# A change to a kernel

A Trainium2 kernel in Tile. Each change is traced through the code before it is run; then its result is given, and at the end why.

## The kernel

This version passes the check below. Parts that the changes do not touch are left out, as marked.

~~~python
from contextlib import ExitStack
from types import SimpleNamespace
import concourse.bass as bass
import concourse.tile as tile
from concourse import mybir
from concourse._compat import with_exitstack
from concourse.masks import make_identity, make_lower_triangular, make_upper_triangular
F32 = mybir.dt.float32
BF16 = mybir.dt.bfloat16
I32 = mybir.dt.int32
AF = mybir.ActivationFunctionType
ALU = mybir.AluOpType
# ... lines 13 to 15 left out
P = 128
B = 4
L = 1024
T = B * L
D = 256
C = D // P
W = 512
NBLK = T // W
BPI = L // W
NT = T // P
TPI = L // P
TPB = W // P
EPS = 1e-5
NH = 4
HD = 64
NXBC = 4
DCONV = 4
NSE = 64
E = 8
HID = 1024
NHC = HID // P
TW = 256
SUB = TW // P
NE = NT - TPI
EARLY = (2 * NE * P - E * (TW - 1)) // TW
TILES = (2 * T + E * (TW - 1)) // TW - EARLY
FIRM = 2 * T // TW + E // 2 - EARLY
G = 16
AWAY = 1024.0
NMOE = C * HID + NHC * D + NHC + D
NG = 3
# ... lines 47 to 53 stand in the diff
ROWS = {
    "dt_bias": 4, "A_log": 4, "Dp": 4, "g_b": 1, "theta_b": 1, "phi_b": 1,
    "bv": 256, "bg": 8, "b_v": 256, "b_lstm": 768,
}
NCOL = sum(COLS.values())
NROW = sum(ROWS.values())
IN_ORDER = {
    mybir.EngineType.PE, mybir.EngineType.DVE, mybir.EngineType.Activation, mybir.EngineType.Pool
}
NW = {"w_l0": 260 + 512 + 256 + 64, "w_l2": 768 + 8, "w_l3": 768, "w_u": 768, "w_v": 768}
ZDT = D + NH
def _bc(ap, axis, n):
    a = ap.unsqueeze(axis)
    shape = list(a.shape)
    shape[axis] = n
    return a.to_broadcast(shape)
def _setup(s):
# ... lines 71 to 73 left out
    rows = s.const.tile([P, NROW], F32, name="rows")
    nc.scalar.dma_start(rows, s.d["rows"].to_broadcast([P, NROW]))
    s.col, s.row = {}, {}
    for held, sizes, src in ((s.col, COLS, cols), (s.row, ROWS, rows)):
        at = 0
        for name, n in sizes.items():
            held[name] = src[:, at : at + n]
            at += n
    s.ident = s.const.tile([P, P], F32, name="ident")
    make_identity(nc, s.ident)
    s.upper = s.const.tile([P, P], F32, name="upper")
    make_upper_triangular(nc, s.upper, diag=True)
    s.lower = s.const.tile([P, P], F32, name="lower")
    make_lower_triangular(nc, s.lower, diag=False)
# ... lines 88 to 92 left out
    s.power = s.const.tile([P, TPI], F32, name="power")
# ... lines 94 to 96 left out
    s.acc = s.dram.tile([T + P, D], F32, name="acc")
    zero = s.const.tile([P, D + 2], F32, name="zero")
    nc.gpsimd.memset(zero, 0.0)
    for v in (s.xn, s.acc):
# ... lines 101 to 113 left out
def _normalise(s, pool, dst, src, mv):
    _scaled(s, dst, src, mv, _rstd(s, pool, mv))
# ... lines 116 to 121 left out
def _scaled(s, dst, src, mv, rstd):
    for j in range(dst.shape[1]):
        s.nc.vector.tensor_scalar(
            dst[:, j, :], src[:, j, :], mv[:, j, 0:1], rstd[:, j : j + 1],
            ALU.subtract, ALU.mult,
        )
def _turn(s, p, src, k):
    for j in range(src.shape[1]):
        s.nc.tensor.transpose(p[:, j, :], src[:, j, bass.ts(k, P)], s.ident)
def _layer0_and_1(s):
    nc, tc = s.nc, s.tc
    off = DCONV - 1
    with ExitStack() as ctx:
        keep = ctx.enter_context(tc.tile_pool(name="l0_keep", bufs=1))
        w = keep.tile([P, C, NW["w_l0"]], F32, name="w_l0")
# ... lines 137 to 150 stand in the diff
            zs=[keep.tile([P, TPI, D], F32, name=f"zs{b}") for b in range(B)],
            dtr=keep.tile([P, NT, NH], F32, name="dtr"),
            ss=keep.tile([P, NT], F32, name="ss"),
# ... lines 154 to 178 stand in the diff
        one = ctx.enter_context(tc.tile_pool(name="proj_one", bufs=1))
        pool = ctx.enter_context(tc.tile_pool(name="proj", bufs=2))
        ps = ctx.enter_context(tc.tile_pool(name="proj_ps", bufs=3, space=PSUM))
        turner = one.tile([P, C, 3 + P], F32, name="turner")
        for k in range(C):
# ... lines 184 to 189 stand in the diff
            x = pool.tile([P, C, W], F32, name="x", bufs=3)
            for k in range(C):
                nc.sync.dma_start(x[:, k, :], s.d["x"][b, k * P : (k + 1) * P, t0 : t0 + W])
            for j in range(TPB):
                n = i * TPB + j
                p = ps.tile([P, C, 3 + P], F32, name="p_x", bufs=2)
                for k in range(C):
                    nc.tensor.matmul(
                        p[:, k, :], x[:, k, bass.ts(j, P)], turner[:, k, :], start=True, stop=True
                    )
                nc.scalar.copy(s.rows[:, n, :].rearrange("p (k q) -> p k q", k=C), p[:, :, 3:])
                nc.vector.tensor_copy(v.of_x[:, n], p[:, :, :3])
            at = slice(i * TPB, (i + 1) * TPB)
            held[i] = _moments(s, pool, lambda j: s.rows[:, i * TPB + j, :], TPB)
            un = pool.tile([P, TPB, D], F32, name="un")
            _normalise(s, pool, un, s.rows[:, at, :], held[i])
            nc.gpsimd.tensor_add(s.rows[:, at, :], s.rows[:, at, :], _bc(v.beta, 1, TPB))
            held[i] = un
        def turn(i):
            u = pool.tile([P, C, W], F32, name="u")
            for k in range(C):
                p = ps.tile([P, W], F32, name="p_w", bufs=4)
                _turn(s, p.rearrange("p (j t) -> p j t", t=P), held[i], k)
                nc.scalar.activation(
                    u[:, k, :], p, AF.Identity,
                    bias=s.col["norm_b"][:, k : k + 1], scale=s.col["norm_g"][:, k : k + 1],
                )
            held[i] = u
        def project(i):
            u = held.pop(i)
            b, t0 = divmod(i * W, L)
            for j in range(TPB):
                n = t0 // P + j
                p = ps.tile([P, ZDT], F32, name="p_z", bufs=2)
                for k in range(C):
                    nc.tensor.matmul(
                        p, u[:, k, bass.ts(j, P)], v.w_zdt[:, k, :], start=k == 0, stop=k == C - 1
                    )
                nc.scalar.activation(v.zs[b][:, n, :], p[:, :D], AF.Silu)
                nc.vector.tensor_add(v.dtr[:, b * TPI + n, :], p[:, D:], s.row["dt_bias"])
            for m in range(NXBC):
                p = ps.tile([P, W], F32, name="p_w", bufs=4)
                for k in range(C):
                    nc.tensor.matmul(
                        p, v.w_xbc[:, k, bass.ts(m, P)], u[:, k, :], start=k == 0, stop=k == C - 1
                    )
# ... lines 236 to 253 stand in the diff
        for i in range(NBLK):
            if i + 2 < NBLK:
                load(i + 2)
            if i + 1 < NBLK:
                turn(i + 1)
# ... lines 259 to 266 stand in the diff
    dt = keep.tile(shape, F32, name="dt")
    a = keep.tile(shape, F32, name="a")
    head = keep.tile(shape, F32, name="head")
    total = keep.tile(shape, F32, name="total")
    tail = keep.tile(shape, F32, name="tail")
    e = pool.tile(shape, F32, name="e", bufs=1)
    nc.vector.scalar_tensor_tensor(e, dtr, -1.0, dtr, ALU.mult, ALU.max)
    nc.scalar.activation(e, e, AF.Exp, scale=-1.0)
    e1 = pool.tile(shape, F32, name="e1", bufs=1)
    nc.vector.tensor_scalar_add(e1, e, 1.0)
    num = pool.tile(shape, F32, name="num", bufs=1)
    nc.scalar.activation(num, e1, AF.Ln)
    none = pool.tile(shape, F32, name="none", bufs=1)
    nc.vector.tensor_single_scalar(none, e1, 1.0, ALU.is_equal)
    nc.vector.tensor_add(num, num, none)
    den = pool.tile(shape, F32, name="den", bufs=1)
    nc.vector.scalar_tensor_tensor(den, e1, -1.0, none, ALU.add, ALU.add)
    nc.vector.reciprocal(den, den)
    nc.vector.tensor_mul(num, num, den)
    nc.vector.tensor_mul(num, num, e)
    nc.vector.scalar_tensor_tensor(dt, dtr, 0.0, num, ALU.max, ALU.add)
    na = pool.tile([P, NH], F32, name="na")
    nc.scalar.activation(na, s.row["A_log"], AF.Exp)
    nc.vector.scalar_tensor_tensor(a, dt, -1.0, _bc(na, 1, NT), ALU.mult, ALU.mult)
    flat = a.rearrange("p n h -> p (n h)")
    for mat, dst in ((s.upper, head), (s.ones, total), (s.lower, tail)):
        p = ps.tile([P, ZDT], F32, name="p_z", bufs=2)[:, : NT * NH]
        nc.tensor.matmul(p, mat, flat, start=True, stop=True)
# ... lines 295 to 360 stand in the diff
        for j in range(TPB):
            n = i * TPB + j
            nc.vector.tensor_scalar_mul(diag[:, j, :], s.ident, rstd[:, n : n + 1])
        for k in range(C):
            p = small(P, W)
            for j in range(TPB):
                nc.tensor.matmul(
                    p[:, bass.ts(j, P)], v.zs[b][:, i * TPB + j, bass.ts(k, P)], diag[:, j, :],
                    start=True, stop=True,
                )
            nc.scalar.activation(
                yT[:, k, bass.ts(i, W)], p, AF.Identity, accum_out=part[:, k, i : i + 1]
# ... lines 373 to 416 stand in the diff
        pool = ctx.enter_context(tc.tile_pool(name="l1", bufs=1))
        ps = ctx.enter_context(tc.tile_pool(name="l1_ps", bufs=1, space=PSUM))
        def new(name, *shape):
            return pool.tile([P, *shape], F32, name=name)
        w2, wg = new("w2", C), new("wg", C)
        nc.gpsimd.tensor_mul(w2, s.col["w_w"], s.col["w_w"])
        nc.gpsimd.tensor_mul(wg, s.col["w_w"], s.col["bn_gamma"])
        all3 = new("all3", NT, 3)
        nc.vector.tensor_add(all3, v.of_x[:, :, 0, :], v.of_x[:, :, 1, :])
        nc.vector.tensor_add(all3, all3, v.of_y)
        g = new("g", NT)
        nc.vector.tensor_scalar(g, all3[:, :, 2], s.row["g_b"], 1.0 / L, ALU.add, ALU.mult)
        prod = new("prod", NT)
        nc.vector.scalar_tensor_tensor(
            prod, all3[:, :, 1], s.row["phi_b"], g, ALU.add, ALU.mult
        )
        dot = new("dot", B)
        nc.vector.tensor_reduce(dot, prod.rearrange("p (b n) -> p b n", b=B), AX.X, ALU.add)
# ... lines 435 to 437 left out
        nc.vector.scalar_tensor_tensor(
            y.rearrange("p (b n) -> p b n", b=B),
            all3[:, :, 0].rearrange("p (b n) -> p b n", b=B), s.row["theta_b"],
            _bc(dots, 2, TPI), ALU.add, ALU.mult,
        )
        def total(name, values):
            p = ps.tile([P, 1], F32, name=name)
            nc.tensor.matmul(p, s.ones, values, start=True, stop=True)
            mean = new(f"{name}_mean", 1)
            nc.vector.tensor_scalar_mul(mean, p, 1.0 / T)
            return mean
        part = new("part", 1)
        nc.vector.tensor_reduce(part, y, AX.X, ALU.add)
        mean = total("sum", part)
        nc.vector.tensor_scalar(y, y, mean, None, ALU.subtract)
        square = new("square", NT)
        part2 = new("part2", 1)
        nc.vector.scalar_tensor_tensor(square, y, 1.0, y, ALU.mult, ALU.mult, accum_out=part2)
        var = total("sum2", part2)
        scale = new("scale", C)
        nc.vector.tensor_scalar(scale, w2, var, EPS, ALU.mult, ALU.add)
        nc.gpsimd.tensor_tensor(scale, scale, s.power[:, :C], ALU.pow)
        nc.gpsimd.tensor_mul(scale, scale, wg)
        p = ps.tile([P, D], F32, name="p_row")
        for k in range(C):
            diag = new(f"diag{k}", P)
            nc.vector.tensor_scalar_mul(diag, s.ident, scale[:, k : k + 1])
            nc.tensor.matmul(p[:, bass.ts(k, P)], s.ones, diag, start=True, stop=True)
        s.l1_row = s.const.tile([P, D], F32, name="l1_row")
        nc.vector.tensor_copy(s.l1_row, p)
def _layer2_attention(s):
# ... lines 469 to 472 left out
    scale = D**-0.5
    own = s.choice = ExitStack()
    mine = own.enter_context(tc.tile_pool(name="choice", bufs=2))
    one = own.enter_context(tc.tile_pool(name="choice_ps", bufs=1, space=PSUM))
    with ExitStack() as ctx:
        keep = ctx.enter_context(tc.tile_pool(name="l2_keep", bufs=1))
        pool = ctx.enter_context(tc.tile_pool(name="l2", bufs=2))
        ps = ctx.enter_context(tc.tile_pool(name="l2_ps", bufs=2, space=PSUM))
        def wide():
            return ps.tile([P, W], F32, name="p_w", bufs=3)
        def slim():
            return wide()[:, :D]
        def single():
            return one.tile([P, W], F32, name="p_one")
        m_qk = keep.tile([P, C, D], F32, name="m_qk")
        b_qk = keep.tile([P, C], F32, name="b_qk")
        for m in range(C):
            p = slim()
            for k in range(C):
                nc.tensor.matmul(
                    p, wq[:, k, bass.ts(m, P)], wk[:, k, :], start=k == 0, stop=k == C - 1
                )
            nc.scalar.copy(m_qk[:, m, :], p)
            p = slim()
            for k in range(C):
                nc.tensor.matmul(
                    p[:, :1], wk[:, k, bass.ts(m, P)], s.col["bq"][:, k : k + 1],
# ... lines 500 to 502 left out
        def front(b):
            v = SimpleNamespace(
                u=pool.tile([P, C, L], F32, name="u"), q=pool.tile([P, C, L], F32, name="q"),
                v=pool.tile([P, TPI, D], F32, name="v"),
            )
            un = {}
            def norm(i, parts=1):
                n = b * TPI + i * TPB
                un[i] = pool.tile([P, TPB, D], F32, name="un")
                for lo in range(0, TPB, TPB // parts):
                    at = slice(lo, lo + TPB // parts)
                    mine = s.rows[:, n + at.start : n + at.stop, :]
                    for j in range(TPB // parts):
                        m = n + lo + j
                        nc.vector.scalar_tensor_tensor(
                            mine[:, j, :], s.l1_row, s.l1_y[:, m : m + 1], mine[:, j, :],
                            ALU.mult, ALU.add,
                        )
                    mv = _moments(s, pool, lambda j: mine[:, j, :], TPB // parts)
                    _normalise(s, pool, un[i][:, at, :], mine, mv)
            def turn(i):
                for k in range(C):
                    p = wide()
                    _turn(s, p.rearrange("p (j t) -> p j t", t=P), un[i], k)
                    dst = v.u[:, k, bass.ts(i, W)]
                    if k % 2:
                        nc.vector.tensor_copy(dst, p)
                    else:
                        nc.scalar.copy(dst, p)
            def query(i):
                for m in range(C):
                    p = wide()
                    for k in range(C):
                        nc.tensor.matmul(
                            p, m_qk[:, k, bass.ts(m, P)], v.u[:, k, bass.ts(i, W)],
# ... lines 538 to 556 left out
        def give(first, last, pool=mine, wide=wide):
# ... lines 558 to 562 left out
            held = {}
            def moments(lo, hi):
                mine = s.rows[:, lo:hi, :]
# ... lines 566 to 606 left out
        def scores(g):
# ... lines 608 to 620 left out
            total = pool.tile([P, 1], F32, name="total", bufs=4)
            nc.scalar.activation(
                pr, p.rearrange("p h w -> p (h w)"), AF.Exp, bias=top, scale=scale,
                accum_out=total,
# ... lines 625 to 627 left out
        def turned(pr):
            prT = pool.tile([P, TPI, P], F32, name="prT")
            for h in range(BPI):
# ... lines 631 to 635 left out
                dst = prT[:, h * TPB : (h + 1) * TPB, :].rearrange("p n t -> p (n t)")
# ... lines 637 to 654 left out
        now, before = scores(0), None
# ... lines 656 to 679 left out
        s.last = [lambda f=f: f() for f in give(NT - TPB, NT, wide=single)]
# ... lines 681 to 685 left out
        ps = ctx.enter_context(tc.tile_pool(name="moe_ps", bufs=2, space=PSUM))
# ... lines 687 to 743 left out
def _of_picks(s, pool, name, values, n):
    nc, v = s.nc, s.plan
    small = pool.tile([P, E], BF16, name=f"{name}_e")
    nc.vector.tensor_copy(small, values)
    mine = pool.tile([P, 2 * n, E], BF16, name="mine", bufs=1)
# ... lines 749 to 834 left out
def _table(s, pool, p_t, tab):
# ... lines 836 to 841 left out
    for g in range(2 * n // G):
# ... lines 843 to 847 left out
        right = pool.tile([P, G, 2, h], BF16, name="right")
# ... lines 849 to 863 left out
    row = pool.tile([P, h], F32, name="row", bufs=1)
# ... lines 865 to 873 left out
    v.left = pool.tile([P, NT, 2, P], BF16, name="left")
    v.before = pool.tile([P, NT + 1, E], F32, name="before")
# ... lines 876 to 885 left out
            ("rows", [tiles * SUB], I32), ("second", [tiles * SUB, 2], F32),
# ... lines 887 to 902 left out
def _fetch(s, pool):
# ... lines 904 to 915 left out
    def rows(tab, i):
# ... lines 917 to 924 left out
    f.weights, f.rows, f.at = weights, rows, at
# ... lines 926 to 931 left out
def _expert_tiles(s, pool, ps, tiles, aside=None):
# ... lines 933 to 944 left out
    for i, (tab, number) in enumerate(tiles):
        wt, mine = f.held.pop(0), f.got.pop(0)
# ... lines 947 to 966 left out
        for j in range(SUB):
# ... lines 968 to 974 left out
            tc.keep_in_program_order(
                nc.vector.scalar_tensor_tensor(
                    gate[:, :2], mine[j][:, D:], 1.0, tab.second[:, n, :], ALU.mult, ALU.mult,
                    accum_out=gate[:, 2:],
# ... lines 979 to 987 left out
def _layer3_attention(s):
# ... lines 989 to 991 left out
    with ExitStack() as ctx:
        u, a, lam, b_q = s.u, s.a, s.lam, s.b_q
        keep = ctx.enter_context(tc.tile_pool(name="l3_keep", bufs=1))
# ... lines 995 to 999 left out
        with ExitStack() as body:
            pool = body.enter_context(tc.tile_pool(name="l3", bufs=2))
            ps = body.enter_context(tc.tile_pool(name="l3_ps", bufs=2, space=PSUM))
            def front(b):
                un = pool.tile([P, TPI, D], F32, name="un")
                mine = s.rows[:, b * TPI : (b + 1) * TPI, :]
                for i in range(BPI):
# ... lines 1007 to 1011 left out
                    for k in range(C):
                        p = ps.tile([P, W], F32, name="p_w")
                        _turn(s, p.rearrange("p (j t) -> p j t", t=P), un[:, at, :], k)
                        dst = u[:, k, b * L + i * W : b * L + (i + 1) * W]
# ... lines 1016 to 1020 left out
                total = pool.tile([P, C], F32, name="total")
                for m in range(C):
# ... lines 1023 to 1032 left out
                    nc.scalar.activation(
                        key[:, m, :], p.rearrange("p i w -> p (i w)"), AF.Exp, bias=top,
                        accum_out=total[:, m : m + 1],
# ... lines 1036 to 1038 left out
            def back(b, un, key, total):
                kt = pool.tile([P, TPI, D], F32, name="kt")
                for n in range(0, TPI, 2):
# ... lines 1042 to 1047 left out
                    dst = kt[:, n : n + 2, :].rearrange("p n d -> p (n d)")
# ... lines 1049 to 1072 left out
            for _ in range(4):
                nc.tensor.matmul(p[:, :D], s.ident, s.rows[:, 0, :], start=True, stop=True)
            held = front(0)
            for b in range(B):
                after = front(b + 1) if b + 1 < B else None
                back(*held)
                held = after
        pool = ctx.enter_context(tc.tile_pool(name="l3_bn", bufs=2))
        ps = ctx.enter_context(tc.tile_pool(name="l3_bn_ps", bufs=2, space=PSUM))
        with tc.manual_schedule(engines=IN_ORDER):
            _layer3_first(s, pool, ps, bn, wq, wqT)
def _layer3_first(s, pool, ps, bn, wq, wqT):
# ... lines 1085 to 1087 left out
    for m in range(C):
        p = ps.tile([P, W], F32, name="p_w")
        for k in range(C):
            nc.tensor.matmul(
                p.rearrange("p (b t) -> p b t", b=B), wqT[:, k, bass.ts(m, P)],
# ... lines 1093 to 1095 left out
        nc.scalar.activation(
            q[:, m].rearrange("p b t -> p (b t)"), p, AF.Identity,
            bias=s.col["b_q"][:, m : m + 1],
        )
    p = ps.tile([P, W], F32, name="p_w")
    for _ in range(3):
        nc.tensor.matmul(p, s.ident, u[:, 0, :W], start=True, stop=True)
# ... lines 1103 to 1105 left out
    scale = pool.tile([P, C], F32, name="bn_scale", bufs=1)
    nc.gpsimd.tensor_scalar_add(scale, mv[:, :, 1], EPS)
    nc.gpsimd.tensor_tensor(scale, scale, s.power[:, :C], ALU.pow)
    nc.gpsimd.tensor_mul(scale, scale, s.col["gamma"])
    def matrices(b, ms):
        def mm(p):
            for i, m in enumerate(ms):
                for k in range(C):
                    nc.tensor.matmul(
                        p[:, bass.ts(i, D)], wq[:, k, bass.ts(m, P)], lam[:, k, b, :],
                        start=k == 0, stop=k == C - 1,
                    )
        def out(p):
            nc.scalar.copy(
# ... lines 1120 to 1123 left out
    def bias(b):
# ... lines 1125 to 1129 left out
        def out(p):
            nc.scalar.copy(s.bias[:, b, :], p[:, :D])
        return mm, out
    mine = s.rows.rearrange("p (b i) d -> p i b d", b=B)[:, 0]
# ... lines 1134 to 1143 left out
    def scaled(b):
        for m in range(C):
            v = lam[:, m, b, :]
            nc.vector.tensor_scalar(
                v, v, mv[:, m, 0:1], scale[:, m : m + 1], ALU.subtract, ALU.mult
            )
            nc.scalar.activation(v, v, AF.Identity, bias=s.col["beta"][:, m : m + 1])
    def added(b):
        nc.vector.tensor_add(mine[:, b, :], mine[:, b, :], p_u[b // 2][:, b % 2, :])
        stats = pool.tile([P, nc.vector.BN_STATS_DIM], F32, name="stats", bufs=4)
        nc.vector.bn_stats(stats, mine[:, b, :])
        nc.vector.bn_aggr(moments[:, b, :], stats)
    def normalised(first, last):
        at = slice(first, last)
        _normalise(s, pool, un[:, at, :], mine[:, at, :], moments[:, at, :])
    def turned(first, last):
        for k in range(C):
            for b in range(first, last):
                nc.tensor.transpose(p_t[k][:, bass.ts(b, P)], un[:, b, bass.ts(k, P)], s.ident)
# ... lines 1163 to 1178 left out
    p_t += [ps.tile([P, W], F32, name="p_w") for _ in range(C)]
    turned(0, B // 2)
    other()
    turned(B // 2, B)
    for k in range(C):
        dst = s.u3_first[:, k, :].rearrange("p (g b t) -> p b g t", b=B, t=SG)
        src = p_t[k].rearrange("p (b g t) -> p b g t", b=B, t=SG)
        if k % 2:
            nc.vector.tensor_copy(dst, src)
        else:
            nc.scalar.copy(dst, src)
    s.rest = [matrices(B - 1, list(range(C)))] + [bias(b) for b in range(B)]
def _lstm_constants(s, pool):
    nc = s.nc
    s.w_u, s.w_v = (pool.tile([P, C, NW[n]], F32, name=n) for n in ("w_u", "w_v"))
    for n, w in (("w_u", s.w_u), ("w_v", s.w_v)):
        nc.scalar.dma_start(w, s.d[n].rearrange("(k p) n -> p k n", p=P))
    for v in (s.w_u, s.w_v, s.row["b_lstm"].unsqueeze(1)):
        io = v.rearrange("p k (j g q) -> p (k j) g q", j=NJ, g=NG)[:, :, 1:, :]
        nc.vector.tensor_scalar_mul(io, io, 0.5)
    nc.vector.tensor_scalar_mul(s.w_v, s.w_v, 0.5)
    Q = NG * C * 32
    s.gate_bias = pool.tile([P, Q], F32, name="gate_bias")
    for j in range(NJ):
        at = slice(32 * j, 32 * (j + 1))
        nc.scalar.copy(s.gate_bias[at, :], s.row["b_lstm"][at, j * Q : (j + 1) * Q])
    s.top = pool.tile([P, P], F32, name="top_row")
    nc.vector.tensor_copy(s.top, s.ident[:, 0:1].to_broadcast([P, P]))
    s.pick = pool.tile([P, SG, NJ, 32], F32, name="pick")
    nc.gpsimd.memset(s.pick, 0.0)
    for t in range(SG):
        nc.vector.tensor_copy(
            s.pick[:, t, :, :B],
            s.ident.rearrange("p (j b t) -> p j b t", j=NJ, t=SG)[:, :, :, t],
        )
def _layer3_lstm(s):
    nc, tc = s.nc, s.tc
    w_u, w_v, bias, pick = s.w_u, s.w_v, s.gate_bias, s.pick
    S = C * B
    Q = NG * C * 32
    with ExitStack() as ctx:
        hp = ctx.enter_context(tc.tile_pool(name="lstm_h", bufs=1))
        pool = ctx.enter_context(tc.tile_pool(name="lstm", bufs=3))
        ps = ctx.enter_context(tc.tile_pool(name="lstm_ps", bufs=1, space=PSUM))
        hs = hp.tile([P, L, S], F32, name="hs")
        hv = hs.rearrange("p l (c b) -> p l c b", b=B)
        parts = [slice(g * C * 32, (g + 1) * C * 32) for g in range(NG)]
        pre = [
            [ps.tile([P, W], F32, name=f"pre{i}{g}")[:, : C * 32] for g in range(NG)]
# ... lines 1228 to 1234 left out
        def aside():
            return ps.tile([P, W], F32, name="p_a")
        u3 = {0: s.u3_first}
        def applied(i):
            u3[i] = pool.tile([P, C, W], F32, name="u3", bufs=2)
            by_group = u3[i].rearrange("p c (g b t) -> p c b g t", b=B, t=SG)
            steps = []
            for b in range(B):
                n = b * TPI + i
                v = SimpleNamespace()
                def product(h, k, b=b, n=n, v=v):
                    if h == 0 and k == 0:
                        v.p = ps.tile([P, W], F32, name="p_u")[:, :D]
                        v.mv = pool.tile([P, 2], F32, name="mv")
                        v.stats = pool.tile([P, C, nc.vector.BN_STATS_DIM], F32, name="stats")
                    nc.tensor.matmul(
                        v.p[:, bass.ts(h, P)], s.u[:, k, bass.ts(n, P)] if k < C else s.top,
                        s.a[:, k, b, bass.ts(h, P)] if k < C else s.bias[:, b, bass.ts(h, P)],
                        start=k == 0, stop=k == C,
                    )
                def add(h, n=n, v=v):
                    mine = s.rows[:, n, bass.ts(h, P)]
                    nc.vector.tensor_add(mine, mine, v.p[:, bass.ts(h, P)])
                def stats(h, n=n, v=v):
                    nc.vector.bn_stats(v.stats[:, h, :], s.rows[:, n, bass.ts(h, P)])
# ... lines 1260 to 1266 left out
                def norm(n=n, v=v):
                    v.un = pool.tile([P, D], F32, name="un")
                    nc.scalar.activation(
                        v.un, s.rows[:, n, :], AF.Identity, bias=v.mv[:, 0:1], scale=v.rstd
                    )
                def turn(k, v=v):
                    v.t = aside()[:, :P]
                    nc.tensor.transpose(v.t, v.un[:, bass.ts(k, P)], s.ident)
                def out(k, b=b, v=v):
                    nc.scalar.copy(
# ... lines 1277 to 1280 left out
                steps += [(None, None, f(g, h)) for g in (add, stats) for h in range(2)]
# ... lines 1282 to 1285 left out
        def inputs(i, now=False):
            xg[i] = pool.tile([P, Q], F32, name="xg", bufs=4)
            p = aside()[:, :Q]
            def mm(k):
                for j in range(NJ):
                    nc.tensor.matmul(
                        p[32 * j : 32 * (j + 1), :],
                        u3[i * SG // P][:, k, bass.ts(i % (P // SG), 32)],
                        w_u[:, k, j * Q : (j + 1) * Q], start=k == 0, stop=k == C - 1,
                    )
            def out():
                nc.scalar.copy(xg[i], p)
                nc.gpsimd.tensor_add(xg[i], xg[i], bias)
            if now:
                for k in range(C):
                    mm(k)
                nc.vector.tensor_add(xg[i], p, bias)
            return mm, out
        def residual(i):
            held = {}
            part = pool.tile([P, C, B, P], F32, name="part", bufs=2)
            def mm(c, b):
                held[c, b] = aside()[:, :P]
                nc.tensor.transpose(
                    held[c, b], s.rows[:, b * TPI + i, bass.ts(c, P)], s.ident
                )
            def out(c, b):
                nc.scalar.copy(part[:, c, b, :], held[c, b])
            def store(c, b, last):
                dst, h = part[:, c, b, :], hv[:, bass.ts(i, P), c, b]
                if last:
                    nc.vector.scalar_tensor_tensor(dst, h, 0.5, dst, ALU.mult, ALU.add)
                else:
                    half = pool.tile([P, P], F32, name="half")
                    nc.gpsimd.tensor_scalar_mul(half, h, 0.5)
                    nc.gpsimd.tensor_add(dst, dst, half)
                nc.sync.dma_start(s.out[b, c * P : (c + 1) * P, bass.ts(i, P)], part[:, c, b, :])
# ... lines 1323 to 1335 left out
        def begun():
            held = {}
# ... lines 1338 to 1348 left out
        for t in range(L):
# ... lines 1350 to 1359 left out
            elif i + 2 < L // SG and r in (1, 2):
# ... lines 1361 to 1379 left out
            if t + 1 < L:
# ... lines 1381 to 1383 left out
            col = pool.tile([P, 2 * C, 32], F32, name="col")
            for g in range(2):
                nc.vector.transpose(
                    col[:, g * C : (g + 1) * C, :].rearrange("p n r -> p (n r)"), pre[t % 2][g]
                )
            nc.scalar.activation(
# ... lines 1390 to 1392 left out
                col[:, :, :B], AF.Tanh,
            )
            row = pool.tile([P, C * 32], F32, name="row")
            nc.scalar.activation(row, pre[t % 2][2], AF.Tanh)
            scan = pool.tile([P, 3 * S], F32, name="scan")
            nc.vector.tensor_tensor_scan(
                scan, z[:, 0 : 3 * S], z[:, 26 : 26 + 3 * S], 0.0, ALU.mult, ALU.add
# ... lines 1400 to 1402 left out
            nc.scalar.activation(tc_, cell, AF.Tanh)
# ... lines 1404 to 1406 left out
            nc.vector.transpose(gate.rearrange("p n r -> p (n r)"), row)
            h = hs[:, t, :]
            nc.vector.scalar_tensor_tensor(
                h.rearrange("p (k b) -> p k b", k=C), gate[:, :, :B], 1.0,
                tc_.rearrange("p (k b) -> p k b", k=C), ALU.add, ALU.mult,
            )
            if t + 1 < L:
                nc.vector.scalar_tensor_tensor(
                    tri[(t + 1) % 2][:, 28:52:3], h, 0.5, cell, ALU.mult, ALU.mult
# ... lines 1416 to 1420 left out
            if stores and (t % 8 == 0 or t + 1 == L):
                for f, c, b in stores if t + 1 == L else [stores.pop(0)]:
                    f(c, b, t + 1 == L)
@with_exitstack
def conv_attn_hybrid_kernel(ctx: ExitStack, tc: tile.TileContext, d: dict, out: bass.AP):
    s = SimpleNamespace(tc=tc, nc=tc.nc, d=d, out=out)
    s.const = ctx.enter_context(tc.tile_pool(name="const", bufs=1))
    s.dram = ctx.enter_context(tc.tile_pool(name="dram", bufs=1, space=DRAM))
    rows = ExitStack()
    pool = rows.enter_context(tc.tile_pool(name="rows", bufs=1, side="right"))
    s.rows = pool.tile([P, NT, D], F32, name="rows")
    _setup(s)
    _layer0_and_1(s)
    s.wpool = ctx.enter_context(tc.tile_pool(name="weights", bufs=1))
    with tc.tile_pool(name="plan", bufs=1) as plan, tc.tile_pool(name="moe_in", bufs=1) as first:
# ... lines 1436 to 1440 left out
        rows.close()
        lstm = ctx.enter_context(tc.tile_pool(name="lstm_const", bufs=1, side="right"))
        _layer2_experts(s, lambda: _lstm_constants(s, lstm))
    pool = ctx.enter_context(tc.tile_pool(name="rows", bufs=1))
    s.rows = pool.tile([P, NT, D], F32, name="rows")
    first = [slice(n, n + TPB // 2) for n in range(0, TPI, TPB // 2)]
    for at in first + [slice(n, n + TPB) for n in range(TPI, NT, TPB)]:
        tc.nc.sync.dma_start(
            s.rows[:, at, :],
            s.acc[at.start * P : at.stop * P, :].rearrange("(j p) d -> p j d", p=P),
        )
    with tc.tile_pool(name="l3_u", bufs=1) as pool:
        s.u = pool.tile([P, C, T], F32, name="u")
        s.a = pool.tile([P, C, B, D], F32, name="a")
        s.bias = pool.tile([P, B, D], F32, name="bias")
        s.lam = pool.tile([P, C, B, D], F32, name="lam")
        s.b_q = pool.tile([P, C, P], F32, name="b_q")
        s.u3_first = pool.tile([P, C, W], F32, name="u3_first")
        _layer3_attention(s)
        _layer3_lstm(s)
def _layout(inputs):
    import numpy as np
    i = {k: np.asarray(v) for k, v in inputs.items()}
    l0, l1, l2 = (
        {k[len(p) :]: v for k, v in i.items() if k.startswith(p)}
        for p in ("L0_conv_", "L1_conv_", "L2_attn_")
    )
    moe, l3, lstm = (
        {k[len(p) :]: v for k, v in i.items() if k.startswith(p)}
        for p in ("L2_ffn_", "L3_attn_", "L3_ffn_")
    )
    def chunks(v):
        return v.reshape(-1, P).T
    def gates(name):
        v = np.stack([lstm[f"{name}_{g}"].reshape(-1, C, NJ, 32) for g in ("c", "i", "o")])
        return v.transpose(1, 3, 0, 2, 4).reshape(v.shape[1], -1)
    se1_b = np.zeros((P, 1), l0["se1_b"].dtype)
    se1_b[:NSE, 0] = l0["se1_b"]
    cols = {
# ... lines 1480 to 1485 stand in the diff
    }
    rows = {
        **{k: l0[k] for k in ("dt_bias", "A_log", "Dp")},
        **{k: l1[k] for k in ("g_b", "theta_b", "phi_b")},
        "bv": l2["bv"], "bg": moe["bg"], "b_v": l3["b_v"],
        "b_lstm": gates("b")[0],
    }
    in_w = l0["in_w"].T
    arrays = {
        "x": i["x"].reshape(B, D, L),
        "cols": np.concatenate([cols[k] for k in COLS], 1),
        "rows": np.concatenate([rows[k] for k in ROWS])[None],
        "w_l0": np.concatenate(
            [in_w[:, :D], in_w[:, D + 512 :], in_w[:, D : D + 512], l0["out_w"].T, l0["se1_w"].T], 1
# ... lines 1500 to 1506 stand in the diff
            [
                moe["W1"].reshape(E, C, P, HID).transpose(0, 2, 1, 3).reshape(E * P, -1),
                moe["W2"].reshape(E, NHC, P, D).transpose(0, 2, 1, 3).reshape(E * P, -1),
                moe["b1"].reshape(E, NHC, P).transpose(0, 2, 1).reshape(E * P, -1),
                np.repeat(moe["b2"], P, axis=0),
            ],
            1,
        ),
        "w_l3": np.concatenate([l3["W_qk"][0].T, l3["W_qk"][1], l3["W_v"]], 1),
        "w_q": l3["W_qk"][0],
        "w_u": gates("U"),
        "w_v": gates("V"),
    }
    return {k: np.ascontiguousarray(v) for k, v in arrays.items()}
def kernel(**inputs):
# ... lines 1522 to 1530 left out
    out = nc.dram_tensor("out_0_dram", (B, D, L), F32, kind="ExternalOutput").ap()
# ... lines 1532 to 1534 left out
    return r.results[0]["out_0_dram"].reshape(B, D, 32, 32)
~~~

## The check

Each version is built for the chip and then run in the instruction-level simulator with its race detector on. The run must end, and the outputs must be finite and agree with the reference within bounds. A version can fail by a data race, a semaphore race, a deadlock, NaN or inf, wrong values, a read of memory that it has not written, or a refusal by the build. The simulator fills memory that was never written with NaN and refuses most reads of bytes that still belong to an earlier tile. Tile gives a tile its slot at its first write; tiles of one tag take their slots in the order in which the code first writes them, while other ready work may be reordered; a deadlock over slots is found when the kernel is built.

## Change 1, to the kernel above

~~~diff
--- before.py
+++ after.py
@@ -47,7 +47,7 @@
 NJ = 4
 SG = 8
 COLS = {
-    "norm_g": 2, "norm_b": 2, "conv_w": 16, "conv_b": 4, "rms_w": 2, "se1_b": 1,
+    "norm_g": 2, "norm_b": 2, "conv_w": 16, "conv_b": 4, "rms_w": 2, "se1_b": 1, "se2_b": 2,
     "g_w": 2, "theta_w": 2, "phi_w": 2, "w_w": 2, "bn_gamma": 2,
     "bq": 2, "b_q": 2, "gamma": 2, "beta": 2,
 }
@@ -137,14 +137,16 @@
         nc.scalar.dma_start(w, s.d["w_l0"].rearrange("(k p) n -> p k n", p=P))
         se2 = keep.tile([NSE, D], F32, name="se2")
         nc.scalar.dma_start(se2, s.d["w_se2"])
-        wide = keep.tile([P, 5, D], F32, name="wide")
+        wide = keep.tile([P, 2, D], F32, name="wide")
         nc.scalar.dma_start(
-            wide.rearrange("p i d -> p (i d)"), s.d["wide"].to_broadcast([P, 5 * D])
+            wide.rearrange("p i d -> p (i d)"), s.d["wide"].to_broadcast([P, 2 * D])
         )
         v = SimpleNamespace(
             w_zdt=w[:, :, :ZDT], w_xbc=w[:, :, ZDT : ZDT + 512], w_out=w[:, :, 772:1028],
             w_se1=w[:, :, 1028:1092], se2=se2, se2_b=wide[:, 0, :], beta=wide[:, 1, :],
-            three=wide[:, 2:, :],
+            out_t=keep.tile([P, C, D], F32, name="out_t"),
+            w_in=keep.tile([P, C, NSE], F32, name="w_in"),
+            three=keep.tile([P, C, 3], F32, name="three"),
             of_x=keep.tile([P, NT, C, 3], F32, name="of_x"),
             of_y=keep.tile([P, NT, 3], F32, name="of_y"),
             xbc=[keep.tile([P, NXBC, off + L], F32, name=f"xbc{b}") for b in range(B)],
@@ -154,25 +156,33 @@
         )
         for x in v.xbc:
             nc.gpsimd.memset(x[:, :, :off], 0.0)
-        for k in range(C):
-            nc.vector.tensor_scalar_mul(
-                v.w_out[:, k, :], v.w_out[:, k, :], s.col["rms_w"][:, k : k + 1]
-            )
-        _project(s, v, keep)
-        v.dt, v.decay, v.total, v.tail = v.decays
-        with ExitStack() as body:
+        with tc.tile_pool(name="conv", bufs=2, side="right") as conv, ExitStack() as body:
+            _project(s, v, keep, conv)
+            v.dt, v.decay, v.total, v.tail = v.decays
             pools = SimpleNamespace(
                 scan=body.enter_context(tc.tile_pool(name="ssm", bufs=2)),
                 out=body.enter_context(tc.tile_pool(name="out", bufs=2)),
                 ps=body.enter_context(tc.tile_pool(name="ssm_ps", bufs=2, space=PSUM)),
             )
+            held = {}
             for b in range(B):
-                _scan(s, v, pools, b)
-                if b > 0:
-                    _out(s, v, pools, b - 1)
-            _out(s, v, pools, B - 1)
+                for c in range(TPI):
+                    _scan(s, v, pools, b, c)
+                    if b == 0 and c % 2 == 0:
+                        _convolve_last(s, v, pools, conv, c // 2)
+                    if b == 0 and c == TPI - 1:
+                        _out_weights(s, v, pools)
+                    if b > 0 and c == 1:
+                        held = _attention(s, v, pools, b - 1)
+                    if b > 0 and c > 1:
+                        _out(s, v, pools, b - 1, c - 2, held, "p_o")
+            last = _attention(s, v, pools, B - 1)
+            for j in range(TPI - 2, TPI):
+                _out(s, v, pools, B - 2, j, held, "ptr")
+            for j in range(TPI):
+                _out(s, v, pools, B - 1, j, last, "ptr")
         _layer1(s, v)
-def _project(s, v, keep):
+def _project(s, v, keep, conv):
     nc, tc = s.nc, s.tc
     off = DCONV - 1
     with ExitStack() as ctx:
@@ -184,6 +194,8 @@
             nc.vector.tensor_copy(turner[:, k, 3:], s.ident)
             for j, name in enumerate(("theta_w", "phi_w", "g_w")):
                 nc.vector.tensor_copy(turner[:, k, j : j + 1], s.col[name][:, k : k + 1])
+        for j, name in enumerate(("theta_w", "phi_w", "g_w")):
+            nc.gpsimd.tensor_copy(v.three[:, :, j], s.col[name])
         held = {}
         def load(i):
             b, t0 = divmod(i * W, L)
@@ -236,18 +248,8 @@
                 nc.scalar.copy(v.xbc[b][:, m, off + t0 : off + t0 + W], p)
         def convolve(b):
             for m in range(NXBC):
-                x = v.xbc[b][:, m, :]
-                acc = pool.tile([P, L], F32, name="acc")
-                tap = s.col["conv_w"][:, m * DCONV : (m + 1) * DCONV]
-                nc.scalar.activation(
-                    acc, x[:, off:], AF.Identity,
-                    bias=s.col["conv_b"][:, m : m + 1], scale=tap[:, off:],
-                )
-                for j in range(off):
-                    nc.vector.scalar_tensor_tensor(
-                        acc, x[:, j : j + L], tap[:, j : j + 1], acc, ALU.mult, ALU.add
-                    )
-                nc.scalar.activation(x[:, off:], acc, AF.Silu)
+                acc = _convolution(s, v, conv, b, m)
+                nc.scalar.activation(v.xbc[b][:, m, off:], acc, AF.Silu)
         load(0)
         load(1)
         turn(0)
@@ -259,8 +261,30 @@
             project(i)
             if i == NBLK - 1:
                 v.decays = _decays(s, keep, pool, ps, v.dtr)
-            if i % BPI == BPI - 1:
+            if i % BPI == BPI - 1 and i + 1 < NBLK:
                 convolve(i // BPI)
+def _convolution(s, v, conv, b, m):
+    nc = s.nc
+    off = DCONV - 1
+    x = v.xbc[b][:, m, :]
+    acc = conv.tile([P, L], F32, name="acc")
+    tap = s.col["conv_w"][:, m * DCONV : (m + 1) * DCONV]
+    nc.scalar.activation(
+        acc, x[:, off:], AF.Identity, bias=s.col["conv_b"][:, m : m + 1], scale=tap[:, off:],
+    )
+    for j in range(off):
+        nc.vector.scalar_tensor_tensor(
+            acc, x[:, j : j + L], tap[:, j : j + 1], acc, ALU.mult, ALU.add
+        )
+    return acc
+def _convolve_last(s, v, pools, conv, m):
+    nc = s.nc
+    acc = _convolution(s, v, conv, B - 1, m)
+    dst = v.xbc[B - 1][:, m, DCONV - 1 :]
+    nc.scalar.activation(dst, acc, AF.Tanh, scale=0.5)
+    nc.gpsimd.tensor_scalar_mul(acc, acc, 0.5)
+    nc.gpsimd.tensor_mul(dst, dst, acc)
+    nc.gpsimd.tensor_add(dst, dst, acc)
 def _decays(s, keep, pool, ps, dtr):
     nc, tc = s.nc, s.tc
     shape = [P, NT, NH]
@@ -295,66 +319,86 @@
         nc.scalar.activation(dst.rearrange("p n h -> p (n h)"), p, AF.Exp)
     nc.vector.tensor_mul(tail, tail, dt)
     return dt, (a, head), total, tail
-def _scan(s, v, pools, b):
+def _scan(s, v, pools, b, c):
     nc, pool, ps = s.nc, pools.scan, pools.ps
     (a, head), xbc, zs = v.decay, v.xbc[b], v.zs[b]
     off = DCONV - 1
-    state = pool.tile([P, NH, HD], F32, name="state")
-    for c in range(TPI):
-        n = b * TPI + c
-        t = slice(off + c * P, off + (c + 1) * P)
-        bT, cT = xbc[:, 2, t], xbc[:, 3, t]
-        ptr = ps.tile([P, 4, P], F32, name="ptr")
-        for m in range(3):
-            nc.tensor.transpose(ptr[:, m, :], xbc[:, m, t], s.ident)
-        nc.tensor.matmul(ptr[:, 3, :], bT, cT, start=True, stop=True)
-        xb = pool.tile([P, 3, P], F32, name="xb")
-        nc.scalar.copy(xb, ptr[:, :3, :])
-        gm = pool.tile([P, P], F32, name="gm")
-        nc.vector.tensor_mul(gm, ptr[:, 3, :], s.upper)
-        xh = xb[:, :2, :].rearrange("p c (h d) -> p (c h) d", d=HD)
-        au = pool.tile([P, NH, P], F32, name="au")
-        for h in range(NH):
-            nc.scalar.mul(au[:, h, :], s.upper, a[:, n, h : h + 1])
-        pd = ps.tile([P, NH, P], F32, name="pd", bufs=1)
-        nc.tensor.matmul(pd, s.lower, au, start=True, stop=True)
-        m_h = pool.tile([P, NH, P], F32, name="m_h")
-        nc.scalar.activation(m_h, pd, AF.Exp)
-        nc.vector.tensor_mul(m_h, m_h, _bc(gm, 1, NH))
-        xdt = pool.tile([P, NH, HD], F32, name="xdt")
-        nc.gpsimd.tensor_mul(xdt, xh, _bc(v.dt[:, n, :], 2, HD))
-        py = ps.tile([P, NH, HD], F32, name="py", bufs=1)
-        for h in range(NH):
-            nc.tensor.matmul(py[:, h, :], m_h[:, h, :], xdt[:, h, :], start=True, stop=True)
-        y = pool.tile([P, NH, HD], F32, name="y")
-        nc.gpsimd.tensor_mul(y, xh, _bc(s.row["Dp"], 2, HD))
-        nc.vector.tensor_add(y, y, py)
-        xw = pool.tile([P, NH, HD], F32, name="xw")
-        nc.gpsimd.tensor_mul(xw, xh, _bc(v.tail[:, n, :], 2, HD))
-        pst = ps.tile([P, 2, NH, HD], F32, name="pst")
+    if c == 0:
+        v.state = pool.tile([P, NH, HD], F32, name="state")
+    state = v.state
+    n = b * TPI + c
+    t = slice(off + c * P, off + (c + 1) * P)
+    bT, cT = xbc[:, 2, t], xbc[:, 3, t]
+    ptr = ps.tile([P, 4, P], F32, name="ptr")
+    for m in range(3):
+        nc.tensor.transpose(ptr[:, m, :], xbc[:, m, t], s.ident)
+    nc.tensor.matmul(ptr[:, 3, :], bT, cT, start=True, stop=True)
+    xb = pool.tile([P, 3, P], F32, name="xb")
+    nc.scalar.copy(xb, ptr[:, :3, :])
+    gm = pool.tile([P, P], F32, name="gm")
+    nc.vector.tensor_mul(gm, ptr[:, 3, :], s.upper)
+    xh = xb[:, :2, :].rearrange("p c (h d) -> p (c h) d", d=HD)
+    au = pool.tile([P, NH, P], F32, name="au")
+    for h in range(NH):
+        nc.scalar.mul(au[:, h, :], s.upper, a[:, n, h : h + 1])
+    pd = ps.tile([P, NH, P], F32, name="pd", bufs=1)
+    nc.tensor.matmul(pd, s.lower, au, start=True, stop=True)
+    m_h = pool.tile([P, NH, P], F32, name="m_h")
+    nc.scalar.activation(m_h, pd, AF.Exp)
+    nc.vector.tensor_mul(m_h, m_h, _bc(gm, 1, NH))
+    xdt = pool.tile([P, NH, HD], F32, name="xdt")
+    nc.gpsimd.tensor_mul(xdt, xh, _bc(v.dt[:, n, :], 2, HD))
+    py = ps.tile([P, NH, HD], F32, name="py", bufs=1)
+    for h in range(NH):
+        nc.tensor.matmul(py[:, h, :], m_h[:, h, :], xdt[:, h, :], start=True, stop=True)
+    y = pool.tile([P, NH, HD], F32, name="y")
+    nc.gpsimd.tensor_mul(y, xh, _bc(s.row["Dp"], 2, HD))
+    nc.vector.tensor_add(y, y, py)
+    xw = pool.tile([P, NH, HD], F32, name="xw")
+    nc.gpsimd.tensor_mul(xw, xh, _bc(v.tail[:, n, :], 2, HD))
+    pst = ps.tile([P, 2, NH, HD], F32, name="pst")
+    if c > 0:
+        nc.tensor.matmul(pst[:, 0], cT, state, start=True, stop=True)
+        y_in = pool.tile([P, NH, HD], F32, name="y_in")
+        nc.vector.tensor_mul(y_in, pst[:, 0], _bc(head[:, n, :], 2, HD))
+        nc.vector.tensor_add(y, y, y_in)
+    if c < TPI - 1:
+        nc.tensor.matmul(pst[:, 1], xb[:, 2, :], xw, start=True, stop=True)
         if c > 0:
-            nc.tensor.matmul(pst[:, 0], cT, state, start=True, stop=True)
-            y_in = pool.tile([P, NH, HD], F32, name="y_in")
-            nc.vector.tensor_mul(y_in, pst[:, 0], _bc(head[:, n, :], 2, HD))
-            nc.vector.tensor_add(y, y, y_in)
-        if c < TPI - 1:
-            nc.tensor.matmul(pst[:, 1], xb[:, 2, :], xw, start=True, stop=True)
-            if c > 0:
-                nc.vector.tensor_mul(state, state, _bc(v.total[:, n, :], 2, HD))
-                nc.vector.tensor_add(state, state, pst[:, 1])
-            else:
-                nc.vector.tensor_copy(state, pst[:, 1])
-        nc.vector.tensor_mul(zs[:, c, :], zs[:, c, :], y.rearrange("p h d -> p (h d)"))
-        sq = pool.tile([P, D], F32, name="sq")
-        nc.scalar.activation(sq, zs[:, c, :], AF.Square, accum_out=v.ss[:, n : n + 1])
-def _out(s, v, pools, b):
+            nc.vector.tensor_mul(state, state, _bc(v.total[:, n, :], 2, HD))
+            nc.vector.tensor_add(state, state, pst[:, 1])
+        else:
+            nc.vector.tensor_copy(state, pst[:, 1])
+    nc.vector.tensor_mul(zs[:, c, :], zs[:, c, :], y.rearrange("p h d -> p (h d)"))
+    sq = pool.tile([P, D], F32, name="sq")
+    nc.scalar.activation(sq, zs[:, c, :], AF.Square, accum_out=v.ss[:, n : n + 1])
+def _out_weights(s, v, pools):
+    nc, pool, ps = s.nc, pools.out, pools.ps
+    for k in range(C):
+        nc.vector.tensor_scalar_mul(
+            v.w_out[:, k, :], v.w_out[:, k, :], s.col["rms_w"][:, k : k + 1]
+        )
+    for m in range(C):
+        p = ps.tile([P, W], F32, name="p_o")
+        for k in range(C):
+            nc.tensor.transpose(p[:, bass.ts(k, P)], v.w_out[:, k, bass.ts(m, P)], s.ident)
+        nc.scalar.copy(v.out_t[:, m, :], p[:, :D])
+    p = ps.tile([P, W], F32, name="p_o")
+    for m in range(C):
+        for k in range(C):
+            nc.tensor.matmul(
+                p[:, bass.ts(m, NSE)], v.out_t[:, k, bass.ts(m, P)], v.w_se1[:, k, :],
+                start=k == 0, stop=k == C - 1,
+            )
+    nc.scalar.copy(v.w_in.rearrange("p m n -> p (m n)"), p[:, : C * NSE])
+def _attention(s, v, pools, b):
     nc, pool, ps = s.nc, pools.out, pools.ps
     def small(*shape):
         return ps.tile([P, W], F32, name="p_o")[: shape[0], : shape[1]]
     rstd = pool.tile([P, TPI], F32, name="rstd")
     nc.gpsimd.tensor_scalar(rstd, v.ss[:, bass.ts(b, TPI)], 1.0 / D, EPS, ALU.mult, ALU.add)
     nc.gpsimd.tensor_tensor(rstd, rstd, s.power, ALU.pow)
-    yT = pool.tile([P, C, L], F32, name="yT", bufs=1)
+    yT = pool.tile([P, C, L], F32, name="yT")
     part = pool.tile([P, C, BPI], F32, name="part")
     for i in range(BPI):
         diag = pool.tile([P, TPB, P], F32, name="diag")
@@ -373,44 +417,46 @@
             )
     pooled = pool.tile([P, C], F32, name="pooled")
     nc.vector.tensor_reduce(pooled, part, AX.X, ALU.add)
-    p = small(P, C)
+    p = small(NSE, 1)
+    for k in range(C):
+        nc.tensor.matmul(p, v.w_in[:, k, :], pooled[:, k : k + 1], start=k == 0, stop=k == C - 1)
+    hdn = pool.tile([NSE, P], F32, name="hdn")
+    nc.scalar.activation(
+        hdn, p.to_broadcast([NSE, P]), AF.Relu, bias=s.col["se1_b"][:NSE], scale=1.0 / L
+    )
+    p = small(P, D + C)
+    nc.tensor.matmul(p[:, :D], hdn, v.se2, start=True, stop=True)
+    for k in range(C):
+        nc.tensor.matmul(
+            p[:, D + k : D + k + 1], v.se2[:, bass.ts(k, P)], hdn[:, :1], start=True, stop=True
+        )
+    att = pool.tile([P, D + C], F32, name="att")
+    nc.vector.tensor_add(att[:, :D], p[:, :D], v.se2_b)
+    nc.vector.tensor_add(att[:, D:], p[:, D:], s.col["se2_b"])
+    nc.scalar.activation(att, att, AF.Tanh, scale=0.5)
+    nc.vector.tensor_scalar(att, att, 0.5, 0.5, ALU.mult, ALU.add)
+    mine = pool.tile([P, C, 3], F32, name="mine")
+    nc.vector.tensor_mul(mine, v.three, _bc(att[:, D:], 2, 3))
+    p = small(P, C * 3)
     for m in range(C):
         for k in range(C):
             nc.tensor.matmul(
-                p[:, m : m + 1], v.w_out[:, k, bass.ts(m, P)], pooled[:, k : k + 1],
+                p[:, 3 * m : 3 * (m + 1)], v.out_t[:, k, bass.ts(m, P)], mine[:, k, :],
                 start=k == 0, stop=k == C - 1,
             )
-    mean = pool.tile([P, C], F32, name="mean")
-    nc.vector.tensor_scalar_mul(mean, p, 1.0 / L)
-    p = small(NSE, 1)
+    w = pool.tile([P, C, D + 3], F32, name="w_att")
+    nc.vector.tensor_mul(w[:, :, :D], v.w_out, _bc(att[:, :D], 1, C))
+    nc.scalar.copy(w[:, :, D:], p.rearrange("p (m i) -> p m i", i=3))
+    return yT, w
+def _out(s, v, pools, b, j, held, tag):
+    nc = s.nc
+    yT, w = held
+    n = b * TPI + j
+    p = pools.ps.tile([P, W], F32, name="p_y", tag=tag)[:, : D + 3]
     for k in range(C):
-        nc.tensor.matmul(p, v.w_se1[:, k, :], mean[:, k : k + 1], start=k == 0, stop=k == C - 1)
-    hdn = pool.tile([NSE, P], F32, name="hdn")
-    nc.scalar.activation(hdn, p.to_broadcast([NSE, P]), AF.Relu, bias=s.col["se1_b"][:NSE])
-    p = small(P, D)
-    nc.tensor.matmul(p, hdn, v.se2, start=True, stop=True)
-    att = pool.tile([P, D], F32, name="att")
-    nc.vector.tensor_add(att, p, v.se2_b)
-    nc.scalar.activation(att, att, AF.Tanh, scale=0.5)
-    nc.vector.tensor_scalar(att, att, 0.5, 0.5, ALU.mult, ALU.add)
-    w = pool.tile([P, C, D + 3], F32, name="w_att")
-    nc.vector.tensor_mul(w[:, :, :D], v.w_out, _bc(att, 1, C))
-    for k in range(C):
-        for j in range(3):
-            junk = pool.tile([P, D], F32, name="junk")
-            nc.vector.scalar_tensor_tensor(
-                junk, w[:, k, :D], 1.0, v.three[:, j, :], ALU.mult, ALU.mult,
-                accum_out=w[:, k, D + j : D + j + 1],
-            )
-    for j in range(TPI):
-        n = b * TPI + j
-        p = small(P, D + 3)
-        for k in range(C):
-            nc.tensor.matmul(
-                p, yT[:, k, bass.ts(j, P)], w[:, k, :], start=k == 0, stop=k == C - 1
-            )
-        nc.vector.tensor_add(s.rows[:, n, :], s.rows[:, n, :], p[:, :D])
-        nc.scalar.copy(v.of_y[:, n, :], p[:, D:])
+        nc.tensor.matmul(p, yT[:, k, bass.ts(j, P)], w[:, k, :], start=k == 0, stop=k == C - 1)
+    nc.vector.tensor_add(s.rows[:, n, :], s.rows[:, n, :], p[:, :D])
+    nc.scalar.copy(v.of_y[:, n, :], p[:, D:])
 def _layer1(s, v):
     nc, tc = s.nc, s.tc
     with ExitStack() as ctx:
@@ -1480,6 +1526,7 @@
         **{k: chunks(l0[k]) for k in ("norm_g", "norm_b", "conv_b", "rms_w")},
         "conv_w": l0["conv_w"].reshape(NXBC, P, DCONV).transpose(1, 0, 2).reshape(P, -1),
         "se1_b": se1_b,
+        "se2_b": chunks(l0["se2_b"]),
         **{k: chunks(l1[k]) for k in ("g_w", "theta_w", "phi_w", "w_w", "bn_gamma")},
         "bq": chunks(l2["bq"]), "b_q": chunks(l3["b_qk"][0]),
         **{k: chunks(l3[k]) for k in ("gamma", "beta")},
@@ -1500,7 +1547,7 @@
         ),
         "w_se2": l0["se2_w"].T,
         "wide": np.concatenate(
-            [l0["se2_b"]] + [l1[k].reshape(-1) for k in ("bn_beta", "theta_w", "phi_w", "g_w")]
+            [l0["se2_b"], l1["bn_beta"]]
         )[None],
         "w_l2": np.concatenate([l2["Wq"], l2["Wk"], l2["Wv"].T, moe["Wg"]], 1),
         "moe": np.concatenate(
~~~

### Trace

1. The hunks, in order.
- `COLS` gains `"se2_b": 2`; later column offsets move by 2.
- `wide` shrinks to `[P, 2, D]`; `keep` gains `out_t`, `w_in`, `three`.
- The `rms_w` scaling moves; SBUF pool `conv` (bufs 2, right side) opens; the scan loop interleaves `_scan`, `_convolve_last`, `_out_weights`, `_attention`, `_out`.
- `_project` takes `conv`; GpSimd fills `v.three`.
- `convolve` calls `_convolution` (tag `acc`).
- Batch 3's convolution becomes `_convolve_last`.
- `_scan` runs per chunk; `_out_weights` is new (tag `p_o`); `yT` loses `bufs=1`.
- `_attention` is rewritten; `_out` takes tag `p_o` or `ptr`.
- `_layout` adds `se2_b` after `se1_b`; `wide` holds two vectors.

2. Layout. `cols` is concatenated in `COLS` order and sliced in the same order. `chunks` of 256 values gives `[128, 2]`, matching 2. `wide` is `se2_b` then `bn_beta`, 512 values, read as `wide[:, 0, :]` and `wide[:, 1, :]`. The passing code called `.reshape(-1)` on `bn_beta`; the new line does not. Is `bn_beta` one-dimensional? Its shape is left out. The passing `rows` entry concatenates `l1` biases unreshaped with `dt_bias`, which speaks only for those. The weights `theta_w`, `phi_w`, `g_w` shared that comprehension, which explains the reshape without implying anything of `bn_beta`. This stays undecided.

3. SBUF while `_project` runs, per partition.
- `rows` 32·256·4 = 32768; `w` 2·1092·4 = 8736; `se2` 1024; `wide` 2048; `out_t` 2048; `w_in` 512; `three` 32; `of_x` 768; `of_y` 384; `xbc` 4·16432 = 65728; `zs` 32768; `dtr` 512; `ss` 128; five decay tiles 2560. Sum 150016.
- Visible constants: `rows` 1558·4 = 6232, `ident`/`upper`/`lower`/`ones` 2048, `zero` 1032, `l1_row` 1024, columns about 250: roughly 10600.
- `proj`: `x` 12288, `un` 8192, `u` 8192, five temporaries 2560, `turner` 1048; `conv` 8192 replaces the former `acc` tag. Sum 40472.
- Total about 201 KB against roughly 208 KiB = 212992 usable, per the Trainium skill, "SBUF — State Buffer". It is slightly smaller than before, since `wide` lost 3072.

4. SBUF during the scan. Base 160.6 KB plus `conv` 8192.
- `ssm`, two buffers each: `state` 1024, `xb` 1536, `gm` 512, `au` 2048, `m_h` 2048, `xdt`, `y`, `xw`, `y_in`, `sq` 1024 each = 12288·2 = 24576.
- `out`: `yT` 8192·2 = 16384, `diag` 4096, `hdn` 1024, `att` 1032·2 = 2064, `w_att` 2072·2 = 4144, small tiles under 400: about 28100.
- Total: 150016 + 10600 + 8192 + 24576 + 28100 = 221484. That exceeds about 208 KiB by about 8.5 KB.

5. Does the passing version agree with this limit? Before the change, in the same phase: `keep` had `wide` 5120 and none of the new tiles, so 150016 + 3072 − 2592 = 150496. Constants 10600, `ssm` 24576, `out`: `yT` 8192, `diag` 4096, `hdn` 1024, `att` 2048, `w_att` 4144, `junk` 2048, small 300 = 21852. Total 207524, which is about 5.5 KB under about 208 KiB. The passing version fits the limit. Growth: `conv` +8192, `yT` +8192, `junk` −2048, `keep` −480, about +13.9 KB.

6. Recount of the large items. `xbc[b]` is `[P, NXBC, off + L]` = 4·1027·4 = 16432 each, four of them. `zs[b]` is 8·256·4 = 8192 each, four. `s.rows` lives in a pool opened before `_layer0_and_1` and closed only at `rows.close()`. `with tc.tile_pool(name="conv", ...) as conv, ExitStack() as body` keeps `conv` open across `ssm` and `out`. All pools use `bufs=2`, and only `yT` had an override. Without any visible constant the sum is 210884, about 2,000 under the limit; the `rows` constant of 6232 alone puts it at 217116. The total of 221484 is 216.3 KiB: over 208 KiB, under the 224 KiB = 229376 active. The same page takes 16 KiB off for the descriptor scratch, so 208 KiB is the stated budget. The tags are live together: `acc` at b=0, two `yT` at the tail, but each pool holds its tags' slots while open. The build runs out of SBUF at these pools.

7. PSUM banks in `ssm_ps`: `ptr` 2, `pd` 1, `py` 1, `pst` 2, `p_o` 2 = 8. `p_y` reuses `p_o` or `ptr`, both 2048 bytes with two buffers. `proj_ps` has closed when `_project` returns. Eight banks suffice.

8. Slots. `yT` and `w_att` have two buffers. `_attention(0)` runs at b=1, c=1; `_out` covers j = c−2 = 0..5 for c = 2..7. At b=2, c=1, `held` is overwritten by `_attention(1)`. Where are j = 6, 7 of batch 0 written? The tail loop `for j in range(TPI - 2, TPI): _out(s, v, pools, B - 2, j, held, "ptr")` covers batch 2 only. At b=2, c=0 and c=1 no `_out` is called. So batches 0 and 1 lack j = 6, 7: n = 6, 7, 14, 15. No slot cycle results, since `yT` has two buffers and the last reader of each `yT` comes before the first write of the next but one.

9. What follows from the missing calls. `v.of_y[:, n, :]` is written only by `nc.scalar.copy(v.of_y[:, n, :], p[:, D:])` in `_out`. `_layer1` reads the whole tile: `nc.vector.tensor_add(all3, all3, v.of_y)`. Four of 32 entries were never written; `of_y` lives in `keep`. If the build succeeds, this read meets unwritten bytes on every schedule: a refused read. `s.rows` also misses the addition for those tiles.

10. Remaining places.
- `_convolve_last`: m = c // 2 = 0..3 at c = 0, 2, 4, 6. tanh(a/2)·(a/2) + a/2 equals SiLU; operands are SBUF, legal on GpSimd. It precedes `_scan(3, ·)`.
- `_out_weights` runs at b=0, c=7, before the first `_attention`. `out_t[:, m]` holds w_out transposed; `w_in` = w_out·se1 contracts output channels; `scale=1.0 / L` restores the mean. Groups m=0 and m=1 share a bank but run one after the other, so a later `start` clears bits, not finished data.
- `att[:, D:]` is the column form; `mine` times `out_t` reproduces the three sums.
- `state` is written at c=0 before its read at c=1.

11. Weighing. Two faults. The missing `_out` calls are certain and would give an unwritten read of `of_y` in `_layer1`. The space total of about 221.5 KB exceeds the stated budget of about 208 KiB, and a build refusal comes before any run. The sum rests on printed shapes and on the skill's budget, and the passing version sits just under it. The forecast is a refusal for lack of SBUF; should the budget be nearer 224 KiB, the `of_y` read fails instead. A pass is not expected.

Verdict before the run: the build refuses it (chance of passing: 2 in 100).

### Result

The version was refused by the build.

~~~text
ValueError: Not enough space for pool "out" with 27.375 kb per partition, max_allocated=0 in MemoryType.SB. There was 19.78125 kb per partition left
  Pool allocated at kernel.py:164
  line 1580, in kernel: conv_attn_hybrid_kernel(tc, d, out)
~~~

## Trying a fix

Steps 4 to 6 found it: pool "out" needs 27.375 kb and 19.78125 is left, 7.59375 short, while `conv` holds 8 kb past its last use at `c == 6`. Opening `out` after `conv` closes suffices. Step 8's missing `_out` calls need mending too.

~~~diff
--- before.py
+++ after.py
@@ -157,10 +157,10 @@
         for x in v.xbc:
             nc.gpsimd.memset(x[:, :, :off], 0.0)
-        with tc.tile_pool(name="conv", bufs=2, side="right") as conv, ExitStack() as body:
+        with ExitStack() as early, ExitStack() as body:
+            conv = early.enter_context(tc.tile_pool(name="conv", bufs=2, side="right"))
             _project(s, v, keep, conv)
             v.dt, v.decay, v.total, v.tail = v.decays
             pools = SimpleNamespace(
                 scan=body.enter_context(tc.tile_pool(name="ssm", bufs=2)),
-                out=body.enter_context(tc.tile_pool(name="out", bufs=2)),
                 ps=body.enter_context(tc.tile_pool(name="ssm_ps", bufs=2, space=PSUM)),
             )
@@ -172,5 +172,9 @@
                         _convolve_last(s, v, pools, conv, c // 2)
                     if b == 0 and c == TPI - 1:
+                        early.close()
+                        pools.out = body.enter_context(tc.tile_pool(name="out", bufs=2))
                         _out_weights(s, v, pools)
+                    if b > 1 and c < 2:
+                        _out(s, v, pools, b - 2, TPI - 2 + c, held, "p_o")
                     if b > 0 and c == 1:
                         held = _attention(s, v, pools, b - 1)
~~~

Closing `conv` returns 8 kb on the right side, so 27.78125 kb stand against 27.375, a margin of 0.40625. `yT` keeps two buffers. The added calls run before `held` is replaced and write the remaining rows of `of_y` for batches 0 and 1. PSUM stays at eight banks. The risks are the thin margin and the unseen shape of `bn_beta`; a pass is likely. Chance of passing: 85 in 100.

The patched version passed the check.

The build accepts the patched version and the check passes, so the patch cures the fault; it was not run on a chip. `yT` keeps two buffers and the scan keeps its interleaving. As `out` reuses bytes of `conv`, its first tiles there wait for the last use of `acc`. The early close and the added `_out` calls were tested together, so neither is proven alone. Restoring `bufs=1` on `yT` would also make room.

## Why change 1 failed

A pool must fit in the SBUF that the open pools leave free, and it takes room for every tag times its buffers. Before the change `yT` had one buffer, and `acc` lived in `proj`, which closed before the scan.

The second fault's rule is that a tile that a `tensor_add` reads whole must first be written whole: `_layer1` reads all of `of_y`. Before the change `_out` wrote all eight tiles of each batch.

On a chip. The build refuses this version, so no program exists and nothing reaches a chip.

The trace in hindsight. Step 4 decided the refusal, and its 28100 for `out` is close to the true 28032. Step 8 holds as well; the refusal came before the read of step 9 could be run.

Step 3 is false in "`rows` 1558·4 = 6232": `NROW` is 1303, or 5212 bytes, so the constants are about 9536, not 10600. This carries on. Step 4's "221484" is about 220352, and the shortfall is 7776 bytes, not "about 8.5 KB". Step 5's "207524" is about 206460. Step 6's "217116" is 216096. The same error stands in step 3's "about 201 KB" (about 200 KB), step 4's "160.6 KB" (about 159.6 KB), step 5's "5.5 KB under" (about 6.5 KB), step 6's "216.3 KiB" (about 215.2 KiB) and step 11's "about 221.5 KB" (about 220.4 KB); no conclusion changes.

Step 6 is also false in "All pools use `bufs=2`, and only `yT` had an override": `l0_keep` has `bufs=1`, and `pd` and `py` in `ssm_ps` override theirs. It holds only for `conv`, `ssm` and `out`. Its "The tags are live together" is false as well: `acc` is last used at `b == 0`, `c == 6`, and `yT` is first written at `b == 1`. The space is short because the pools are open together, as the rest of that sentence says.

The size of `ones` rested on left-out lines. The refusal settles the budget doubt of step 11 near 208 KiB. Step 2's `bn_beta` doubt is settled by the patched version, which passes with that line unchanged.

To carry over. When a change keeps a pool open into a later phase, or drops a `bufs=1` from a large tile, add up every tag times its buffers over all pools open in that phase and compare the sum with the usable SBUF per partition. When it splits a loop into delayed calls, list which indices each batch still covers.
